# A change to a kernel

A Trainium2 kernel in raw Bass. Each change is traced through the code before it is run; then its result is given, and at the end why.

## The inputs

From the reference program:

~~~python
kernel_name = 'mk_hybrid_d1_jaxref_r8_5a811f'
~~~

The reference program's inputs, by name, type and shape:

~~~text
L0_attn_a_u: float32 [16, 256, 128]
L0_attn_a_w_in: float32 [128, 384]
L0_attn_a_b_in: float32 [384]
L0_attn_a_sf_w: float32 [384, 3]
L0_attn_a_sf_b: float32 [384]
L0_attn_a_f_w1: float32 [3, 64]
L0_attn_a_f_b1: float32 [64]
L0_attn_a_freq1: float32 [64]
L0_attn_a_f_w2: float32 [64, 64]
L0_attn_a_f_b2: float32 [64]
L0_attn_a_freq2: float32 [64]
L0_attn_a_f_w3: float32 [64, 64]
L0_attn_a_f_b3: float32 [64]
L0_attn_a_freq3: float32 [64]
L0_attn_a_f_wout: float32 [64, 128]
L0_attn_a_filt_bias: float32 [128]
L0_attn_a_w_out: float32 [128, 128]
L0_attn_a_b_out: float32 [128]
L0_attn_b_w_attn: float32 [128, 384]
L0_attn_b_w_proj: float32 [128, 128]
L0_ffn_gate_w: float32 [128, 8]
L0_ffn_sh_gate: float32 [128, 256]
L0_ffn_sh_up: float32 [128, 256]
L0_ffn_sh_down: float32 [256, 128]
L0_ffn_rt_gate: float32 [8, 128, 256]
L0_ffn_rt_up: float32 [8, 128, 256]
L0_ffn_rt_down: float32 [8, 256, 128]
~~~

## The kernel

This version passes the check below. Parts that the changes do not touch are left out, as marked.

~~~python
from contextlib import ExitStack
import numpy as np
import concourse.bass as bass
from concourse import mybir
F32 = mybir.dt.float32
BF16 = mybir.dt.bfloat16
I32 = mybir.dt.int32
U32 = mybir.dt.uint32
ALU = mybir.AluOpType
ACT = mybir.ActivationFunctionType
AX = mybir.AxisListType
P = 128
B, L, D = 16, 256, 128
TILES = B * L // P
PAIR = 4
PAIRS = TILES // PAIR
PT = PAIR * P
NF = 512
TAU = NF // P
SB = L // P
FB = NF // 2 // P
ORDER = 64
E = 8
# ... lines 24 to 26 left out
RING = 4
RT = -(-(TILES + E - 1) // RING) * RING
# ... lines 29 to 34 left out
ROUND = 1.5 * 2.0 ** 23
TWO_PI_HI = 6.28125
TWO_PI_LO = 2 * np.pi - TWO_PI_HI
PI_BELOW = 3.1415925
def packed(columns):
    at, where = 0, {}
# ... lines 41 to 51 left out
FILTER, FILTER_N = packed([("f_w2", ORDER), ("f_w3", ORDER), ("f_wout", D), ("f_vectors", 6)])
def shape_constants():
# ... lines 54 to 58 left out
    decay = np.exp(-t[:, None] * rates[None]) + 0.05
# ... lines 60 to 63 left out
    dft = np.stack([cos, sin], 1)
# ... lines 65 to 78 left out
def wait(eng, sem, value):
    if not isinstance(value, int) or value > 0:
        eng.wait_ge(sem, value)
def hybrid_block(nc, x, weights, filter_weights, f_w1, filt_bias, b_out, rt_gate, rt_up, rt_down,
                 tables, positions, out, phases=4):
    with ExitStack() as ctx:
# ... lines 85 to 88 left out
        bank = [ctx.enter_context(nc.psum_tensor(f"bank{i}", [P, 512], F32)) for i in range(8)]
# ... lines 90 to 102 left out
        decay = table("decay", "p (t d) -> p t d", t=TAU)
        dft = table("dft", "p (t c f) -> p t c f", t=TAU, c=2)
# ... lines 105 to 109 left out
        taps = weight("taps", "p (g k) -> p g k", g=3)
        b_in_sb, sf_b_sb = weight("b_in"), weight("sf_b")
        shared_gate, shared_up = weight("sh_gate"), weight("sh_up")
        shared_down = weight("sh_down", "p (i d) -> p i d", i=IB)
        f_w2_sb, f_w3_sb, f_wout_sb, f_vec = (filter_sb[:, a:b] for a, b in FILTER.values())
        positions_sb = sb("positions_sb", [3, NF])
        f_w1_sb = sb("f_w1_sb", [3, ORDER])
        filt_bias_row = sb("filt_bias_row", [1, D])
# ... lines 118 to 133 left out
        x_loaded = [sem(f"x_loaded{n}") for n in range(3)]
        filter_loaded = sem("filter_loaded")
        tables_loaded = [sem(f"tables_loaded{n}") for n in range(3)]
        weights_loaded = sem("weights_loaded")
# ... lines 138 to 141 left out
        class Norm:
            def __init__(self, name, n):
# ... lines 144 to 151 left out
                self.copied = sem(f"{name}_copied")
# ... lines 153 to 156 left out
        def norm_stats(dve, ln, k, added=None):
            n = ln.n
            if added is not None:
                dve.wait_ge(added, k + 1)
            wait(dve, ln.aggr, k)
            hold_vector(dve)
            for j in range(n):
                dve.bn_stats(stats[:, j, :], residual[:, bass.ds(k * n + j, 1), :]).then_inc(ln.bn, 1)
            dve.wait_ge(ln.bn, n * (k + 1))
            wait(dve, ln.normed, n * k)
            hold_vector(dve)
            for j in range(n):
                last = dve.bn_aggr(step_stats[:, j, :], stats[:, j, :])
            last.then_inc(ln.aggr, 1)
        def norm_rstd(pool, ln, k):
            n = ln.n
            pool.wait_ge(ln.aggr, k + 1)
            pool.tensor_tensor(step_rstd[:, 0:n], step_stats[:, 0:n, 1], eps_tile[:, 0:n], ALU.add).then_inc(ln.eps, 1)
            pool.wait_ge(ln.eps, k + 1)
            pool.tensor_tensor(step_rstd[:, 0:n], step_rstd[:, 0:n], neg_half[:, 0:n], ALU.pow).then_inc(ln.rstd, 1)
        def norm_apply(dve, ln, k):
            n = ln.n
            dve.wait_ge(ln.rstd, k + 1)
            wait(dve, ln.turned, k)
            for j in range(n):
                t = bass.ds(k * n + j, 1)
                dve.tensor_scalar(normed[:, j, :], residual[:, t, :], step_stats[:, j, 0:1], step_rstd[:, j:j + 1],
                                  ALU.subtract, ALU.mult).then_inc(ln.normed, 1)
        def keep_stats(dve, ln, tiles, k, added):
            at = k * tiles
# ... lines 187 to 189 left out
            for j in range(tiles):
                dve.bn_stats(stats[:, j, :], residual[:, bass.ds(at + j, 1), :]).then_inc(ln.bn, 1)
# ... lines 192 to 200 left out
        def norm_turn(pe, ln, k, into):
            n = ln.n
            pe.wait_ge(ln.normed, n * (k + 1))
            wait(pe, ln.copied, k)
# ... lines 205 to 207 left out
        ln_c = Norm("conv_ln", PAIR)
        spectrum = sb("spectrum", [P, 3, FB, D])
        filter_h = sb("filter_h", [ORDER, NF])
        filter_a = sb("filter_a", [ORDER, NF])
        filter_r = sb("filter_r", [ORDER, NF])
        filter_k = sb("filter_k", [P, TAU, D])
        conv_bias = sb("conv_bias", [P, 3])
        conv_edge = sb("conv_edge", [P, 3, 2])
        edge_tmp = sb("edge_tmp", [P, 3, 2])
# ... lines 217 to 222 left out
        flt = sem("flt")
        flt_pe = sem("flt_pe")
        flt_act = sem("flt_act")
        edges_made = sem("edges_made")
# ... lines 227 to 233 left out
        c_value_copied = sem("c_value_copied")
# ... lines 235 to 264 left out
        cmp_e = sb("cmp_e", [P, RT, E - 1])
        tile_expert_f = sb("tile_expert_f", [P, RT])
        tile_expert = sb("tile_expert", [P, RT], I32)
# ... lines 268 to 270 left out
        row_in = sb("row_in", [P, RING, D])
        row_in_t = sb("row_in_t", [P, RING, P])
        row_silu = sb("row_silu", [P, RING, I])
        row_act = sb("row_act", [P, RING, I])
        row_act_t = sb("row_act_t", [P, RING, IB, P])
        row_out = sb("row_out", [P, RING, D])
        normed_all = wide[:]
        class Experts:
            def __init__(self, name, stat_steps):
# ... lines 280 to 294 left out
                self.row_in = [s(f"row_in{r}") for r in range(RING)]
# ... lines 296 to 301 left out
                self.act_copied = s("act_copied")
                self.row_down = s("row_down")
                self.row_out = s("row_out")
                self.row_stored = [s(f"row_stored{r}") for r in range(RING)]
# ... lines 306 to 314 stand in the diff
            steps = n_items // ring
            last_whole = steps - 1 - -(-most // ring)
            def body(i, limit=None):
                for r in range(ring):
                    for lead, part in parts:
                        if limit is None or ring * i + r + lead < limit:
                            part(i + (r + lead) // ring, (r + lead) % ring)
            body(0)
            with eng.Fori(1, last_whole + 1) as i:
# ... lines 324 to 329 stand in the diff
        qk = silu_sh
        q_by_head = prod[:].rearrange("p (r a) (b t) -> p r (a b) t", r=2, b=2)
        v_aug = sb("v_aug", [P, 2, AT, HEADS, HC])
        scores_odd = sb("scores_odd", [P, AT * HEADS * P])
# ... lines 334 to 370 left out
        filter_loads = [(filter_sb[:], filter_weights), (positions_sb[:], positions), (f_w1_sb[:], f_w1),
                        (filt_bias_row[:], filt_bias.rearrange("(a d) -> a d", a=1))]
        table_parts = (0, TABLES["decay"][1], TABLES["inverse_dft"][1], TABLES_N)
# ... lines 374 to 377 left out
        def routed_io(sp, m):
            def load(i, r):
                wait(sp, m.row_turned, RING * i + r - RING + 1)
                sp.dma_start(row_in[:, r, :], sorted_rows[bass.ds((RING * i + r) * P, P), :]
                             ).then_inc(m.row_in[r], 16)
            sp.wait_ge(m.sent, 16 * TILES)
# ... lines 384 to 389 stand in the diff
            a, b = table_parts[1:3]
            sp.dma_start(tables_sb[:, a:b], tables[:, a:b]).then_inc(tables_loaded[1], 16)
            for dst, src in expert_loads:
                sp.dma_start(dst, src).then_inc(loaded_experts, 16)
            sp.wait_ge(const_made, 7)
            sp.dma_start(sorted_rows.rearrange("(t p) d -> p t d", p=P),
                         zeros[:, 0:D].unsqueeze(1).to_broadcast([P, RT, D])).then_inc(zero_rows_stored, 16)
            if phases >= 2:
                routed_io(sp, moe[0])
            if phases >= 4:
                routed_io(sp, moe[1])
            if phases in (1, 3):
                sp.wait_ge(c_added if phases == 1 else a_added, PAIRS if phases == 1 else B)
            for k in range(PAIRS):
                if phases in (2, 4):
                    sp.wait_ge(moe[phases // 2 - 1].summed, k + 1)
                sp.dma_start(out_v[:, k * PAIR:(k + 1) * PAIR, :], residual[:, k * PAIR:(k + 1) * PAIR, :]
                             ).then_inc(stored, 16)
            sp.wait_ge(stored, 16 * PAIRS)
            sp.wait_ge(zero_rows_stored, 16)
            sp.wait_ge(loaded_experts, 16 * len(expert_loads))
            sp.wait_ge(tables_loaded[2], 16)
# ... lines 412 to 417 left out
        def fetch_rows(pool, m):
            for r in range(RING):
                pool.wait_ge(m.row_stored[r], 16 * (RT // RING))
# ... lines 421 to 424 left out
        def experts_pool(pool, m):
            pool.wait_ge(m.ln.kept, m.stat_steps)
            pool.tensor_tensor(rstd[:], mean_var[:, :, 1], eps_tile[:], ALU.add).then_inc(m.ln.eps, 1)
# ... lines 428 to 432 left out
        def _(pool):
# ... lines 434 to 437 left out
            pool.memset(v_aug[:], 0.0).then_inc(const_made, 1)
            pool.memset(state[:], 0.0).then_inc(const_made, 1)
            pool.memset(eps_tile[:], LN_EPS).then_inc(const_made, 1)
            pool.wait_ge(const_made, 7)
# ... lines 442 to 447 stand in the diff
                pool.tensor_tensor(spect_y[:, 0, :], prod[:, 0, :], prod[:, 1, :], ALU.subtract).then_inc(c_spect, 1)
                pool.wait_ge(c_prod, 4 * k + 4)
                pool.tensor_tensor(spect_y[:, 1, :], prod[:, 2, :], prod[:, 3, :], ALU.add).then_inc(c_spect, 1)
            def out_bias(k):
                pool.wait_ge(ln_c.normed, PAIR * (k + 1))
                here = residual[:, bass.ds(k * PAIR, PAIR), :]
# ... lines 454 to 469 stand in the diff
            if phases < 3:
                return
            def clear_future(t):
                def part(i, r):
                    b = 2 * i + r
                    for n in range(2):
                        pool.wait_ge(a_copied, 4 * b + 2 * t + n + 1)
                        wait(pool, a_cleared, 4 * b + 2 * t + n - 3)
                        hold_gpsimd(pool, 2 * t + n)
                        s = scores[r][:, t, (2 * n + 1) * GROUPS:(2 * n + 2) * GROUPS, :]
                        pool.affine_select(out=s, in_=s, compare_op=ALU.is_ge, fill=0.0, base=0,
                                           pattern=[[0, GROUPS], [1, P]], channel_multiplier=-1).then_inc(a_cleared, 1)
                return part
            pipelined(pool, [(4, lambda i, r: norm_rstd(pool, ln_a, 2 * i + r)), (2, clear_future(0)),
# ... lines 484 to 487 left out
        def mm(pe, out_, lhsT, rhs, start=True, stop=True, **kw):
            return pe.matmul(out_, lhsT, rhs, start=start, stop=stop, **kw)
        def experts_pe(pe, m):
            def turn(i, r):
                k = 2 * i + r
                pe.wait_ge(m.ln.normed, PAIR * (k + 1))
                wait(pe, m.ln.copied, k - 1)
# ... lines 495 to 497 left out
            def gate(i, r):
                k = 2 * i + r
                pe.wait_ge(m.ln.copied, k + 1)
                for j in range(PAIR):
                    last = mm(pe, bank[1][:, bass.ds((k * PAIR + j) * E, E)], normed_t[:, j * P:(j + 1) * P],
                              gate_sb)
                last.then_inc(m.logits, 1)
            pipelined(pe, [(1, turn), (0, gate)], PAIRS, 2)
            pe.wait_ge(m.route, 7)
            all_chosen = chosen_b[:].rearrange("p t e -> p (t e)")
            mm(pe, bank[2][:, 0:TILES * E], before_b[:], all_chosen)
            mm(pe, bank[3][:, 0:TILES * E], ones_b[:], all_chosen).then_inc(m.counted, 1)
            def up(i, r):
                k = 2 * i + r
                pe.wait_ge(m.kept, k + 1)
                for b in range(IB):
                    wait(pe, m.act, IB * (k - 1) + b + 1)
                    mm(pe, bank[4 + b][:], shared_gate[:, b * P:(b + 1) * P], normed_all[:, bass.ds(k * PT, PT)])
                    mm(pe, bank[6 + b][:], shared_up[:, b * P:(b + 1) * P], normed_all[:, bass.ds(k * PT, PT)]
                       ).then_inc(m.up, 1)
            def down(i, r):
# ... lines 519 to 521 left out
                for j in range(PAIR):
                    for b in range(IB):
                        last = mm(pe, bank[1][:, j * P:(j + 1) * P], act_sh[:, r, b, j * P:(j + 1) * P],
# ... lines 525 to 527 left out
            pipelined(pe, [(1, up), (0, down)], PAIRS, 2)
# ... lines 529 to 531 left out
            def expert_of(i, r):
                return pe.value_load(tile_expert[0:1, bass.ds(RING * i + r, 1)], min_val=0, max_val=E - 1)
            def expert_columns(e, at, n):
                return experts[:, bass.ds(e * WE + at, n)]
# ... lines 536 to 538 left out
            def row_up(i, r):
                e = up_expert[0]
                pe.wait_ge(m.row_copied, RING * i + r + 1)
                mm(pe, bank[2 + r][:], row_in_t[:, r, :], expert_columns(e, 0, 2 * I)).then_inc(m.row_up, 1)
            def act_turn(i, r):
                pe.wait_ge(m.row_act, RING * i + r + 1)
# ... lines 545 to 547 left out
            def row_down(i, r):
                e = expert_of(i, r)
                pe.wait_ge(m.act_copied, RING * i + r + 1)
                wait(pe, m.row_out, RING * i + r)
                for b in range(IB):
                    last = mm(pe, bank[7][:, 0:D], row_act_t[:, r, b, :], expert_columns(e, 2 * I + b * D, D),
                              start=(b == 0), stop=(b == IB - 1))
                last.then_inc(m.row_down, 1)
            pe.wait_ge(m.route, 8)
            pe.wait_ge(m.added, PAIRS)
# ... lines 558 to 592 stand in the diff
            def forward(k):
                pe.wait_ge(c_value_copied, k + 1)
                wait(pe, c_prod, 4 * k)
                v = value_t[:].rearrange("p (b s) d -> p s b d", s=SB)
                for c in range(2):
                    for f in range(FB):
                        o = bank[4 + c][:, f * 2 * D:(f + 1) * 2 * D].rearrange("p (b d) -> p b d", b=2)
                        for s in range(SB):
                            last = mm(pe, o, dft[:, s, c, f * P:(f + 1) * P], v[:, s, :, :],
                                      start=(s == 0), stop=(s == SB - 1))
                    last.then_inc(c_forward, 1)
            def inverse(k):
                pe.wait_ge(c_spect, 2 * k + 2)
                wait(pe, c_gated, k)
                y = spect_y[:].rearrange("p c (f b d) -> p c f b d", f=FB, b=2)
                for b in range(2):
                    for c in range(2):
                        for f in range(FB):
                            last = mm(pe, bank[6][:, b * L:(b + 1) * L], y[:, c, f, b, :], inverse_dft[:, c, f, :],
                                      start=(c == 0 and f == 0), stop=(c == 1 and f == FB - 1))
                last.then_inc(c_inverse, 1)
            def project_out(k):
                pe.wait_ge(c_gated, k + 1)
                wait(pe, c_added, k)
                for j in range(PAIR):
# ... lines 618 to 645 stand in the diff
            pe.wait_ge(const_made, 9)
            pe.wait_ge(tables_loaded[2], 16)
            experts_pe(pe, moe[0])
            if phases < 3:
# ... lines 650 to 653 left out
            def att_project(i, r):
                b = 2 * i + r
                pe.wait_ge(ln_a.copied, b + 1)
                wait(pe, a_relu, b)
                mm(pe, bank[1][:, 0:L], w_attn_sb[:, 0:D], normed_t[:, 0:L])
                mm(pe, bank[1][:, L:2 * L], w_attn_sb[:, D:2 * D], normed_t[:, 0:L]).then_inc(a_proj, 1)
                for t in range(AT):
                    last = mm(pe, bank[0][:, t * D:(t + 1) * D], normed_t[:, t * P:(t + 1) * P],
# ... lines 662 to 668 left out
            def att_scores(t):
                def part(i, r):
                    b = 2 * i + r
                    pe.wait_ge(a_by_head, b + 1)
                    for g in range(GROUPS):
                        wait(pe, a_copied if g % 2 else a_masked, 4 * b + 2 * t + g // 2)
                        rows_g = slice(32 * g, 32 * g + 32)
                        mm(pe, bank[4 + g % 2][:].rearrange("p (h q) -> p h q", h=GROUPS),
                           qk[rows_g, r, L + t * P:L + (t + 1) * P], q_by_head[rows_g, r, :, t * P:(t + 1) * P]
                           ).then_inc(a_score, 1)
                return part
            def att_state(i, r):
# ... lines 681 to 683 left out
                mm(pe, bank[3][:, 2 * P:2 * P + HEADS * HV].rearrange("p (h e) -> p h e", e=HV), k_tok[:],
# ... lines 685 to 702 left out
            def att_y_back(t):
                def part(i, r):
                    b = 2 * i + r
                    pe.wait_ge(a_y_rows, b + 1)
                    wait(pe, a_y, 2 * b + t)
                    for g in range(GROUPS):
                        last = pe.transpose(bank[2][:, g * P:(g + 1) * P], y_rows[:, t, g, :], ident)
                    last.then_inc(a_y_back, 1)
# ... lines 711 to 734 left out
        def experts_act(act, m):
            def keep(i, r):
# ... lines 737 to 740 left out
                copy(act, normed_t[:], bank[2 * r][:]).then_inc(m.ln.copied, 1)
            pipelined(act, [(0, keep)], PAIRS, 2)
# ... lines 743 to 746 left out
            with act.Fori(0, PAIRS) as k:
# ... lines 748 to 751 left out
            def row_copy(i, r):
                act.wait_ge(m.row_turned, RING * i + r + 1)
                wait(act, m.row_up, RING * i + r - RING + 1)
                copy(act, row_in_t[:, r, :], bank[0][:, 0:P]).then_inc(m.row_copied, 1)
            def row_silu_(i, r):
                act.wait_ge(m.row_up, RING * i + r + 1)
                wait(act, m.row_act, RING * i + r - RING + 1)
                act.activation(row_silu[:, r, :], bank[2 + r][:, 0:I], ACT.Silu).then_inc(m.row_silu, 1)
            def act_copy(i, r):
                act.wait_ge(m.act_turned, RING * i + r + 1)
                wait(act, m.row_down, RING * i + r - RING + 1)
                copy(act, row_act_t[:, r, :, :].rearrange("p b t -> p (b t)"), bank[6][:, 0:I]
                     ).then_inc(m.act_copied, 1)
            def row_store(i, r):
                act.wait_ge(m.row_out, RING * i + r + 1)
                act.dma_start(sorted_out[bass.ds((RING * i + r) * P, P), :], row_out[:, r, :]
                              ).then_inc(m.row_stored[r], 16)
# ... lines 769 to 775 stand in the diff
            act.dma_start(b_out_all[:], b_out.rearrange("(a d) -> a d", a=1).to_broadcast([P, D])
# ... lines 777 to 785 stand in the diff
                copy(act, normed_t[:], bank[0][:]).then_inc(ln_c.copied, 1)
            def copy_value(k):
                act.wait_ge(c_value_turned, k + 1)
                wait(act, c_forward, 2 * k)
                copy(act, value_t[:].rearrange("p j d -> p (j d)"), bank[0][:]).then_inc(c_value_copied, 1)
            def tap2(k):
                act.wait_ge(c_proj, k + 1)
                for g in range(3):
                    if g:
                        wait(act, c_value, k)
                        dst = conv_xv[:, g - 1, :]
                    else:
# ... lines 798 to 811 stand in the diff
            if phases < 3:
                return
            def att_normed(i, r):
                b = 2 * i + r
                act.wait_ge(ln_a.turned, b + 1)
                wait(act, a_vproj, b)
                copy(act, normed_t[:, 0:L], bank[0][:, 0:L]).then_inc(ln_a.copied, 1)
# ... lines 819 to 845 left out
            def att_scores_copy(t):
                def part(i, r):
                    b = 2 * i + r
                    for n in range(2):
                        g = 2 * n + 1
                        act.wait_ge(a_score, AT * GROUPS * b + t * GROUPS + g + 1)
                        wait(act, a_y_mm, b - 1)
                        copy(act, scores[r][:, t, g * GROUPS:(g + 1) * GROUPS, :].rearrange("p h q -> p (h q)"),
                             bank[5][:]).then_inc(a_copied, 1)
# ... lines 855 to 872 left out
        def experts_dve(dve, m):
            dve.wait_ge(m.ln.rstd, 1)
            def apply_kept(i, r):
                k = 2 * i + r
                wait(dve, m.ln.turned, k - 1)
                for j in range(PAIR):
                    t = bass.ds(k * PAIR + j, 1)
                    dve.tensor_scalar(normed_of[r][:, j, :], residual[:, t, :], mean_var[:, t, 0], rstd[:, t],
                                      ALU.subtract, ALU.mult).then_inc(m.ln.normed, 1)
# ... lines 882 to 888 left out
            def then(ins):
                step[0] += 1
                ins.then_inc(m.route, 1)
# ... lines 892 to 901 left out
        def route_rest(dve, m, step, then, bc):
            dve.wait_ge(m.counted, 1)
            tmp = sem_steps
            def t2(ins):
                tmp[1] += 1
                ins.then_inc(tmp[0], 1)
# ... lines 908 to 930 left out
            t2(dve.tensor_tensor(best[:], rstd[:], score[:], ALU.mult))
            if m is moe[0]:
                dve.wait_ge(zero_rows_stored, 16)
        def experts_main(dve, m):
            def gate_up(i, r):
                k = 2 * i + r
                for b in range(IB):
                    dve.wait_ge(m.silu, IB * k + b + 1)
                    wait(dve, m.down, k - 1)
                    dve.tensor_tensor(act_sh[:, r, b, :], silu_sh[:, b, :], bank[6 + b][:], ALU.mult
                                      ).then_inc(m.act, 1)
            def add_shared(i, r):
# ... lines 943 to 945 left out
                dve.tensor_tensor(here, here, bank[1][:].rearrange("p (j d) -> p j d", j=PAIR), ALU.add
                                  ).then_inc(m.added, 1)
            def scale_rows(i, r):
                k = 2 * i + r
                for j in range(PAIR):
                    t = bass.ds(k * PAIR + j, 1)
                    dve.tensor_scalar(rows[:, t, :], residual[:, t, :], mean_var[:, t, 0], best[:, t],
                                      ALU.subtract, ALU.mult).then_inc(m.rows, 1)
# ... lines 954 to 956 left out
            pipelined(dve, [(3, scale_rows), (1, gate_up), (0, add_shared_after)], PAIRS, 2)
            def row_gate_up(i, r):
                dve.wait_ge(m.row_silu, RING * i + r + 1)
                wait(dve, m.act_turned, RING * i + r - RING + 1)
                dve.tensor_tensor(row_act[:, r, :], row_silu[:, r, :], bank[2 + r][:, I:2 * I], ALU.mult).then_inc(m.row_act, 1)
            def row_result(i, r):
                dve.wait_ge(m.row_down, RING * i + r + 1)
                wait(dve, m.row_stored[r], 16 * i)
                dve.tensor_copy(row_out[:, r, :], bank[7][:, 0:D]).then_inc(m.row_out, 1)
            pipelined(dve, [(2, row_gate_up), (0, row_result)])
        def add_routed(dve, m, k, n):
            dve.wait_ge(m.back, 16 * TILES)
            here, got = (a[:, bass.ds(k * n, n), :] for a in (residual, rows))
            dve.tensor_tensor(here, here, got, ALU.add).then_inc(m.summed, 1)
# ... lines 971 to 1024 stand in the diff
                for g in range(3):
                    dve.wait_ge(c_tap2, 3 * k + g + 1)
                    dst = seqs(conv_xv[:, g - 1, :] if g else gates[:, bass.ds(k * PT, PT)])
                    src = seqs(bank[1 + g][:])
                    dve.tensor_tensor(dst[:, :, 0:2], dst[:, :, 0:2],
                                      conv_edge[:, g, :].unsqueeze(1).to_broadcast([P, 2, 2]), ALU.add
                                      ).then_inc(c_edge, 1)
                    dve.wait_ge(c_edge, 3 * k + g + 1)
                    dve.scalar_tensor_tensor(dst[:, :, 1:L], src[:, :, 0:L - 1], taps[:, g, 1:2], dst[:, :, 1:L],
                                             ALU.mult, ALU.add).then_inc(c_tap1, 1)
                    dve.wait_ge(c_tap1, 3 * k + g + 1)
                    dve.scalar_tensor_tensor(dst[:, :, 2:L], src[:, :, 0:L - 2], taps[:, g, 0:1], dst[:, :, 2:L],
                                             ALU.mult, ALU.add).then_inc(c_conv, 1)
                dve.wait_ge(c_conv, 3 * k + 3)
                wait(dve, c_value_turned, k)
                dve.tensor_tensor(value_c[:], conv_xv[:, 0, :], conv_xv[:, 1, :], ALU.mult).then_inc(c_value, 1)
            def products(k):
                wait(dve, c_spect, 2 * k)
                for n, (c, part) in enumerate(((0, 0), (1, 1), (1, 2), (0, 1))):
                    dve.wait_ge(c_forward, 2 * k + c + 1)
                    dve.tensor_tensor(
                        prod[:, n, :].rearrange("p (f b d) -> p f b d", f=FB, b=2),
                        bank[4 + c][:].rearrange("p (f b d) -> p f b d", f=FB, b=2),
                        spectrum[:, part, :, :].unsqueeze(2).to_broadcast([P, FB, 2, D]), ALU.mult).then_inc(c_prod, 1)
            def gate(k):
                dve.wait_ge(c_inverse, k + 1)
                wait(dve, c_out, k)
                dve.tensor_tensor(gated[:], bank[6][:], gates[:, bass.ds(k * PT, PT)], ALU.mult).then_inc(c_gated, 1)
            def add_conv(k):
                dve.wait_ge(c_out, k + 1)
                dve.wait_ge(c_bias, k + 1)
                here = residual[:, bass.ds(k * PAIR, PAIR), :]
                dve.tensor_tensor(here, here, bank[7][:].rearrange("p (j d) -> p j d", j=PAIR), ALU.add
# ... lines 1058 to 1090 stand in the diff
            dve.wait_ge(tables_loaded[2], 16)
            dve.wait_ge(const_made, 9)
            def experts_vector(m):
                route_rest(dve, m, *experts_dve(dve, m))
# ... lines 1095 to 1097 left out
            if phases < 3:
                with dve.Fori(0, PAIRS) as k:
                    add_routed(dve, moe[0], k, PAIR)
                return
            def att_in(i, r):
                b = 2 * i + r
                add_routed(dve, moe[0], b, AT)
                norm_stats(dve, ln_a, b, moe[0].summed)
            def att_feature_sum(i, r):
# ... lines 1107 to 1109 left out
                dve.scalar_tensor_tensor(qk[:, r, :], att_exp, 1.0, att_relu, ALU.min, ALU.add).then_inc(a_qk, 1)
            def att_mask(t):
                def part(i, r):
                    b = 2 * i + r
                    for n in range(2):
                        g = 2 * n
                        dve.wait_ge(a_score, AT * GROUPS * b + t * GROUPS + g + 1)
                        wait(dve, a_y_mm, b - 1)
                        dve.tensor_tensor(scores[r][:, t, g * GROUPS:(g + 1) * GROUPS, :],
                                          bank[4][:].rearrange("p (h q) -> p h q", h=GROUPS),
                                          causal.unsqueeze(1).to_broadcast([P, GROUPS, P]), ALU.mult
                                          ).then_inc(a_masked, 1)
                return part
            def att_state(i, r):
# ... lines 1124 to 1126 left out
                dve.tensor_tensor(state[:, r, :, 0:HV],
                                  bank[3][:, 2 * P:2 * P + HEADS * HV].rearrange("p (h e) -> p h e", e=HV),
                                  own_head.rearrange("p (h e) -> p h e", e=HV), ALU.mult).then_inc(a_state, 1)
            def att_divide(t):
                def part(i, r):
                    b = 2 * i + r
                    dve.wait_ge(a_y_back, 2 * b + t + 1)
                    y = bank[2][:].rearrange("p (h e) -> p h e", e=HC)
                    here = den[:, t * HEADS:(t + 1) * HEADS]
                    wait(dve, a_y, 2 * b + t - 1)
                    dve.tensor_scalar(here, y[:, :, HD], ATT_EPS, None, ALU.add).then_inc(a_den, 1)
                    dve.wait_ge(a_den, 4 * b + 2 * t + 1)
                    dve.reciprocal(here, here).then_inc(a_den, 1)
                    dve.wait_ge(a_den, 4 * b + 2 * t + 2)
                    wait(dve, a_y_turned, b)
                    dve.tensor_tensor(att_y[:, t, :].rearrange("p (h e) -> p h e", e=HD), y[:, :, 0:HD],
                                      here.unsqueeze(2).to_broadcast([P, HEADS, HD]), ALU.mult).then_inc(a_y, 1)
# ... lines 1144 to 1160 left out
FLT_LAYER = 6
FLT_K = 3 * FLT_LAYER + 2
FLT_SPECTRUM = FLT_K + 5
# ... lines 1164 to 1196 left out
~~~

## The check

Each version is built for the chip and then run in the instruction-level simulator with its race detector on. The run must end, and the outputs must be finite and agree with the reference within bounds. A version can fail by a data race, a semaphore race, a deadlock, NaN or inf, wrong values, a read of memory that it has not written, or a refusal by the build. The simulator fills memory that was never written with NaN and refuses most reads of bytes that still belong to an earlier tile.

## Change 1, to the kernel above

~~~diff
--- before.py
+++ after.py
@@ -306,9 +306,11 @@
                 self.back = s("back")
                 self.summed = s("summed")
         moe = [Experts("moe0", PAIRS), Experts("moe1", B)]
-        def pipelined(eng, parts, n_items=RT, ring=RING):
+        def pipelined(eng, parts, n_items=RT, ring=RING, before=None):
             most = max(lead for lead, _ in parts)
             for n in range(-most, 0):
+                if before and n in before:
+                    before[n]()
                 for lead, part in parts:
                     if n + lead >= 0:
                         part((n + lead) // ring, (n + lead) % ring)
@@ -324,6 +326,8 @@
                 body(i)
             for i in range(last_whole + 1, steps):
                 body(i, n_items)
+        def each(part):
+            return lambda i, r: part(i)
         AT = 2
         ln_a = Norm("att_ln", AT)
         att_exp, att_relu = conv_xv[:, 0, :], conv_xv[:, 1, :]
@@ -384,6 +388,7 @@
             pipelined(sp, [(0, load)])
         @block.sync
         def _(sp):
+            sp.dma_start(*filter_loads[0]).then_inc(filter_loaded, 16)
             for n in range(3):
                 a, b = x_parts[n:n + 2]
                 sp.dma_start(residual[:, a:b, :], x_v[:, a:b, :]).then_inc(x_loaded[n], 16)
@@ -442,6 +447,8 @@
             pool.memset(v_aug[:].rearrange("p r t h e -> p (r t h) e")[:, :, HD:HV], 1.0).then_inc(const_made, 1)
             pool.affine_select(out=before_b[:], in_=ones_b[:], compare_op=ALU.is_gt, fill=0.0, base=0,
                                pattern=[[1, P]], channel_multiplier=-1).then_inc(const_made, 1)
+            def norm_rstd_c(k):
+                norm_rstd(pool, ln_c, k)
             def spectrum_sums(k):
                 wait(pool, c_inverse, k)
                 pool.wait_ge(c_prod, 4 * k + 2)
@@ -454,16 +461,7 @@
                 pool.tensor_tensor(here, here, b_out_all[:].rearrange("p (a d) -> p a d", a=1).to_broadcast(
                     [P, PAIR, D]), ALU.add).then_inc(c_bias, 1)
             pool.wait_ge(weights_loaded, 32)
-            norm_rstd(pool, ln_c, 0)
-            norm_rstd(pool, ln_c, 1)
-            out_bias(0)
-            with pool.Fori(0, PAIRS - 2) as k:
-                spectrum_sums(k)
-                norm_rstd(pool, ln_c, k + 2)
-                out_bias(k + 1)
-            spectrum_sums(PAIRS - 2)
-            out_bias(PAIRS - 1)
-            spectrum_sums(PAIRS - 1)
+            pipelined(pool, [(3, each(norm_rstd_c)), (2, each(out_bias)), (1, each(spectrum_sums))], PAIRS, 1)
             if phases < 2:
                 return
             experts_pool(pool, moe[0])
@@ -558,35 +556,37 @@
             pipelined(pe, [(2, load_expert), (0, act_turn), (2, row_up), (3, row_turn), (0, row_down)])
         @block.tensor
         def _(pe):
-            pe.wait_ge(filter_loaded, 16 * len(filter_loads))
-            mm(pe, bank[0][0:ORDER, :], f_w1_sb[:], positions_sb[:]).then_inc(flt_pe, 1)
-            for n, w in enumerate((f_w2_sb, f_w3_sb)):
-                pe.wait_ge(flt_act, n + 1)
-                mm(pe, bank[0][0:ORDER, :], w, filter_h[:]).then_inc(flt_pe, 1)
-            pe.wait_ge(flt_act, 3)
-            for t in range(TAU):
-                last = mm(pe, bank[1][:, t * D:(t + 1) * D], filter_h[:, t * P:(t + 1) * P], f_wout_sb)
-            last.then_inc(flt_pe, 1)
-            pe.wait_ge(flt, FLT_K)
-            pe.wait_ge(tables_loaded[0], 16)
-            pe.wait_ge(tables_loaded[1], 16)
-            pe.wait_ge(weights_loaded, 32)
-            for c in range(2):
-                for f in range(FB):
-                    at = (c * FB + f) * D
-                    for t in range(TAU):
-                        last = mm(pe, bank[2][:, at:at + D], dft[:, t, c, f * P:(f + 1) * P], filter_k[:, t, :],
-                                  start=(t == 0), stop=(t == TAU - 1))
-            last.then_inc(flt_pe, 1)
+            def filter_network():
+                pe.wait_ge(filter_loaded, 16 * len(filter_loads))
+                mm(pe, bank[4][0:ORDER, :], f_w1_sb[:], positions_sb[:]).then_inc(flt_pe, 1)
+                for n, w in enumerate((f_w2_sb, f_w3_sb)):
+                    pe.wait_ge(flt_act, n + 1)
+                    mm(pe, bank[4][0:ORDER, :], w, filter_h[:]).then_inc(flt_pe, 1)
+                pe.wait_ge(flt_act, 3)
+                for t in range(TAU):
+                    last = mm(pe, bank[5][:, t * D:(t + 1) * D], filter_h[:, t * P:(t + 1) * P], f_wout_sb)
+                last.then_inc(flt_pe, 1)
+            def filter_spectrum():
+                pe.wait_ge(flt, FLT_K)
+                pe.wait_ge(tables_loaded[1], 16)
+                for c in range(2):
+                    for f in range(FB):
+                        at = (c * FB + f) * D
+                        for t in range(TAU):
+                            last = mm(pe, bank[6][:, at:at + D], dft[:, t, c, f * P:(f + 1) * P], filter_k[:, t, :],
+                                      start=(t == 0), stop=(t == TAU - 1))
+                last.then_inc(flt_pe, 1)
             def project(k):
                 pe.wait_ge(ln_c.copied, k + 1)
+                if isinstance(k, int) and k == 0:
+                    pe.wait_ge(weights_loaded, 32)
                 wait(pe, c_conv, 3 * k)
                 for g in range(3):
                     last = mm(pe, bank[1 + g][:], w_in_sb[:, g * D:(g + 1) * D], normed_t[:])
                 last.then_inc(c_proj, 1)
             def turn_value(k):
                 pe.wait_ge(c_value, k + 1)
-                pe.wait_ge(ln_c.copied, k + 1)
+                pe.wait_ge(ln_c.copied, min(k + 2, PAIRS) if isinstance(k, int) else k + 2)
                 for j in range(PAIR):
                     last = pe.transpose(bank[0][:, j * P:(j + 1) * P], value_c[:, j * P:(j + 1) * P], ident)
                 last.then_inc(c_value_turned, 1)
@@ -618,28 +618,16 @@
                     last = mm(pe, bank[7][:, j * P:(j + 1) * P], gated[:, j * P:(j + 1) * P], w_out_sb)
                 last.then_inc(c_out, 1)
             def conv_turn(k):
-                wait(pe, c_value_copied, k)
+                wait(pe, c_value_copied, k - 1)
                 norm_turn(pe, ln_c, k, bank[0])
-            pe.wait_ge(flt, FLT_SPECTRUM)
-            conv_turn(0)
-            project(0)
-            turn_value(0)
-            conv_turn(1)
-            forward(0)
-            project(1)
-            inverse(0)
-            with pe.Fori(1, PAIRS - 1) as k:
-                turn_value(k)
-                conv_turn(k + 1)
-                forward(k)
-                project_out(k - 1)
-                project(k + 1)
-                inverse(k)
-            turn_value(PAIRS - 1)
-            forward(PAIRS - 1)
-            project_out(PAIRS - 2)
-            inverse(PAIRS - 1)
-            project_out(PAIRS - 1)
+            def first_turn():
+                pe.wait_ge(tables_loaded[0], 16)
+            def spectrum_first():
+                filter_spectrum()
+                pe.wait_ge(flt, FLT_SPECTRUM)
+            pipelined(pe, [(1, each(turn_value)), (2, each(project)), (0, each(inverse)), (1, each(forward)),
+                           (0, each(project_out)), (3, each(conv_turn))], PAIRS, 1,
+                      {-3: first_turn, -2: filter_network, -1: spectrum_first})
             if phases < 2:
                 return
             pe.wait_ge(loaded_experts, 16 * len(expert_loads))
@@ -769,7 +757,7 @@
             pipelined(act, [(1, act_copy), (3, row_silu_), (4, row_copy), (0, row_store)])
         @block.scalar
         def _(act):
-            for dst, src in filter_loads:
+            for dst, src in filter_loads[1:]:
                 act.dma_start(dst, src).then_inc(filter_loaded, 16)
             act.dma_start(tables_sb[:, 0:table_parts[1]], tables[:, 0:table_parts[1]]).then_inc(tables_loaded[0], 16)
             act.dma_start(weights_sb[:], weights).then_inc(weights_loaded, 16)
@@ -777,9 +765,11 @@
                           ).then_inc(weights_loaded, 16)
             a, b = table_parts[2:4]
             act.dma_start(tables_sb[:, a:b], tables[:, a:b]).then_inc(tables_loaded[2], 16)
-            for n in range(3):
-                act.wait_ge(flt, FLT_LAYER * (n + 1))
-                act.activation(filter_h[:], filter_r[:], ACT.Sin).then_inc(flt_act, 1)
+            def filter_sines():
+                for n in range(3):
+                    act.wait_ge(flt, FLT_LAYER * (n + 1))
+                    act.activation(filter_h[:], filter_r[:], ACT.Sin).then_inc(flt_act, 1)
+                act.wait_ge(edges_made, 4)
             def copy_normed(k):
                 act.wait_ge(ln_c.turned, k + 1)
                 wait(act, c_proj, k)
@@ -798,14 +788,8 @@
                         dst = gates[:, bass.ds(k * PT, PT)]
                     act.activation(dst, bank[1 + g][:], ACT.Identity, bias=conv_bias[:, g:g + 1],
                                    scale=taps[:, g, 2:3]).then_inc(c_tap2, 1)
-            act.wait_ge(edges_made, 4)
-            copy_normed(0)
-            tap2(0)
-            with act.Fori(0, PAIRS - 1) as k:
-                copy_value(k)
-                copy_normed(k + 1)
-                tap2(k + 1)
-            copy_value(PAIRS - 1)
+            pipelined(act, [(1, each(copy_value)), (2, each(tap2)), (3, each(copy_normed))], PAIRS, 1,
+                      {-2: filter_sines})
             if phases < 2:
                 return
             experts_act(act, moe[0])
@@ -971,54 +955,51 @@
         sem_steps = [sem("router_steps"), 0]
         @block.vector
         def _(dve):
-            dve.wait_ge(x_loaded[0], 16)
-            norm_stats(dve, ln_c, 0)
-            norm_apply(dve, ln_c, 0)
-            dve.wait_ge(x_loaded[1], 16)
-            norm_stats(dve, ln_c, 1)
-            dve.wait_ge(weights_loaded, 32)
-            es = [0]
-            def edge_step(ins):
-                es[0] += 1
-                ins.then_inc(edges_made, 1)
-                dve.wait_ge(edges_made, es[0])
-            edge_step(dve.tensor_tensor(conv_edge[:, :, 0], taps[:, :, 0], taps[:, :, 1], ALU.add))
-            edge_step(dve.tensor_tensor(conv_bias[:], conv_edge[:, :, 0], taps[:, :, 2], ALU.add))
-            edge_step(dve.tensor_tensor(conv_bias[:], conv_bias[:], b_in_sb, ALU.mult))
-            edge_step(dve.tensor_tensor(conv_bias[:], conv_bias[:], sf_b_sb, ALU.add))
-            edge_step(dve.tensor_copy(conv_edge[:, :, 1], taps[:, :, 0]))
-            edge_step(dve.tensor_tensor(edge_tmp[:], conv_edge[:], b_in_sb.unsqueeze(2).to_broadcast([P, 3, 2]),
-                                        ALU.mult))
-            edge_step(dve.tensor_scalar(conv_edge[:], edge_tmp[:], -1.0, None, ALU.mult))
             fs = [0]
             def flt_step(ins):
                 fs[0] += 1
                 ins.then_inc(flt, 1)
                 dve.wait_ge(flt, fs[0])
-            for n in range(3):
-                dve.wait_ge(flt_pe, n + 1)
-                flt_step(dve.tensor_scalar(filter_a[:], bank[0][0:ORDER, :], f_vec[:, 2 * n:2 * n + 1],
-                                           f_vec[:, 2 * n + 1:2 * n + 2], ALU.add, ALU.mult))
-                flt_step(dve.tensor_scalar(filter_r[:], filter_a[:], float(1 / (2 * np.pi)), ROUND, ALU.mult, ALU.add))
-                flt_step(dve.tensor_scalar(filter_r[:], filter_r[:], ROUND, None, ALU.subtract))
-                flt_step(dve.scalar_tensor_tensor(filter_a[:], filter_r[:], -TWO_PI_HI, filter_a[:], ALU.mult, ALU.add))
-                flt_step(dve.scalar_tensor_tensor(filter_a[:], filter_r[:], -float(TWO_PI_LO), filter_a[:],
-                                                  ALU.mult, ALU.add))
-                flt_step(dve.tensor_scalar(filter_r[:], filter_a[:], PI_BELOW, -PI_BELOW, ALU.min, ALU.max))
-                assert fs[0] == FLT_LAYER * (n + 1)
-            dve.wait_ge(flt_pe, 4)
-            dve.wait_ge(tables_loaded[0], 16)
-            flt_step(dve.tensor_tensor(filter_k[:], bank[1][:].rearrange("p (t d) -> p t d", t=TAU), decay, ALU.mult))
-            flt_step(dve.tensor_tensor(filter_k[0:1, 0, :], filter_k[0:1, 0, :], filt_bias_row[:], ALU.add))
-            assert fs[0] == FLT_K
-            dve.wait_ge(flt_pe, 5)
-            half = FB * D
-            for part, src in ((0, 0), (1, 1), (2, 0)):
-                flt_step(dve.tensor_copy(spectrum[:, part, :, :].rearrange("p f d -> p (f d)"),
-                                         bank[2][:, src * half:(src + 1) * half]))
-            flt_step(dve.tensor_copy(spectrum[0:1, 2, 0, :], bank[2][0:1, half:half + D]))
-            flt_step(dve.memset(spectrum[0:1, 1, 0, :], 0.0))
-            assert fs[0] == FLT_SPECTRUM
+            def filter_layers():
+                for n in range(3):
+                    dve.wait_ge(flt_pe, n + 1)
+                    flt_step(dve.tensor_scalar(filter_a[:], bank[4][0:ORDER, :], f_vec[:, 2 * n:2 * n + 1],
+                                               f_vec[:, 2 * n + 1:2 * n + 2], ALU.add, ALU.mult))
+                    flt_step(dve.tensor_scalar(filter_r[:], filter_a[:], float(1 / (2 * np.pi)), ROUND, ALU.mult, ALU.add))
+                    flt_step(dve.tensor_scalar(filter_r[:], filter_r[:], ROUND, None, ALU.subtract))
+                    flt_step(dve.scalar_tensor_tensor(filter_a[:], filter_r[:], -TWO_PI_HI, filter_a[:], ALU.mult, ALU.add))
+                    flt_step(dve.scalar_tensor_tensor(filter_a[:], filter_r[:], -float(TWO_PI_LO), filter_a[:],
+                                                      ALU.mult, ALU.add))
+                    flt_step(dve.tensor_scalar(filter_r[:], filter_a[:], PI_BELOW, -PI_BELOW, ALU.min, ALU.max))
+                    assert fs[0] == FLT_LAYER * (n + 1)
+                dve.wait_ge(weights_loaded, 32)
+                es = [0]
+                def edge_step(ins):
+                    es[0] += 1
+                    ins.then_inc(edges_made, 1)
+                    dve.wait_ge(edges_made, es[0])
+                edge_step(dve.tensor_tensor(conv_edge[:, :, 0], taps[:, :, 0], taps[:, :, 1], ALU.add))
+                edge_step(dve.tensor_tensor(conv_bias[:], conv_edge[:, :, 0], taps[:, :, 2], ALU.add))
+                edge_step(dve.tensor_tensor(conv_bias[:], conv_bias[:], b_in_sb, ALU.mult))
+                edge_step(dve.tensor_tensor(conv_bias[:], conv_bias[:], sf_b_sb, ALU.add))
+                edge_step(dve.tensor_copy(conv_edge[:, :, 1], taps[:, :, 0]))
+                edge_step(dve.tensor_tensor(edge_tmp[:], conv_edge[:], b_in_sb.unsqueeze(2).to_broadcast([P, 3, 2]),
+                                            ALU.mult))
+                edge_step(dve.tensor_scalar(conv_edge[:], edge_tmp[:], -1.0, None, ALU.mult))
+            def filter_to_spectrum():
+                dve.wait_ge(flt_pe, 4)
+                dve.wait_ge(tables_loaded[0], 16)
+                flt_step(dve.tensor_tensor(filter_k[:], bank[5][:].rearrange("p (t d) -> p t d", t=TAU), decay, ALU.mult))
+                flt_step(dve.tensor_tensor(filter_k[0:1, 0, :], filter_k[0:1, 0, :], filt_bias_row[:], ALU.add))
+                assert fs[0] == FLT_K
+                dve.wait_ge(flt_pe, 5)
+                half = FB * D
+                for part, src in ((0, 0), (1, 1), (2, 0)):
+                    flt_step(dve.tensor_copy(spectrum[:, part, :, :].rearrange("p f d -> p (f d)"),
+                                             bank[6][:, src * half:(src + 1) * half]))
+                flt_step(dve.tensor_copy(spectrum[0:1, 2, 0, :], bank[6][0:1, half:half + D]))
+                flt_step(dve.memset(spectrum[0:1, 1, 0, :], 0.0))
+                assert fs[0] == FLT_SPECTRUM
             def short_conv(k):
                 def seqs(ap):
                     return ap.rearrange("p (b t) -> p b t", b=2)
@@ -1058,33 +1039,15 @@
                                   ).then_inc(c_added, 1)
             def conv_stats(k):
                 keep_stats(dve, moe[0].ln, PAIR, k, c_added)
-            short_conv(0)
-            norm_apply(dve, ln_c, 1)
-            products(0)
-            short_conv(1)
-            gate(0)
-            dve.wait_ge(x_loaded[2], 16)
-            norm_stats(dve, ln_c, 2)
-            with dve.Fori(1, PAIRS - 2) as k:
-                norm_apply(dve, ln_c, k + 1)
-                products(k)
-                add_conv(k - 1)
-                conv_stats(k - 1)
-                short_conv(k + 1)
-                gate(k)
-                norm_stats(dve, ln_c, k + 2)
-            norm_apply(dve, ln_c, PAIRS - 1)
-            products(PAIRS - 2)
-            add_conv(PAIRS - 3)
-            conv_stats(PAIRS - 3)
-            short_conv(PAIRS - 1)
-            gate(PAIRS - 2)
-            products(PAIRS - 1)
-            add_conv(PAIRS - 2)
-            gate(PAIRS - 1)
-            conv_stats(PAIRS - 2)
-            add_conv(PAIRS - 1)
-            conv_stats(PAIRS - 1)
+            def conv_stats_in(k):
+                if isinstance(k, int):
+                    dve.wait_ge(x_loaded[min(k, 2)], 16)
+                norm_stats(dve, ln_c, k)
+            def conv_apply(k):
+                norm_apply(dve, ln_c, k)
+            pipelined(dve, [(3, each(conv_stats_in)), (3, each(conv_apply)), (2, each(short_conv)), (0, each(gate)),
+                            (1, each(products)), (0, each(add_conv)), (0, each(conv_stats))], PAIRS, 1,
+                      {-2: filter_layers, -1: filter_to_spectrum})
             if phases < 2:
                 return
             dve.wait_ge(c_added, PAIRS)
~~~

### Trace

1. The diff in order.
 - `pipelined` gains `before`, called at negative trips, and `each` drops `r`.
 - SP issues `filter_loads[0]` on `filter_loaded`; ACT issues the other three.
 - Pool: `norm_rstd`, `out_bias` and `spectrum_sums` move into `pipelined` with leads 3, 2, 1.
 - PE: the filter matmuls move from banks 0, 1, 2 to 4, 5, 6 inside closures. The `weights_loaded` wait moves into `project(0)`. `turn_value` waits `ln_c.copied` k+2 (at most 8), and `conv_turn` waits `c_value_copied` k-1.
 - ACT: the sines and the edge wait become a hook.
 - DVE: filter, edges, stats, apply, conv, gate, products, add and keep are reordered.

2. Trip arithmetic. TILES = 16*256/128 = 32, so PAIRS = 8. With ring 1 and most 3, `last_whole` = 8-1-3 = 4. The trips are -3, -2, -1, `body(0)`, Fori i=1..4, then 5, 6, 7 with limit 8. A lead-3 part reaches item 7 at i=4 and is skipped from 5 on; a lead-1 part reaches 7 at i=6. Every item runs once on each engine. `(n+lead)//1` is an int before the loop, and `i + lead` is an expression inside it.

3. Filter load: can two issuing engines upset the semaphore? The only printed waits are for `16 * len(filter_loads)` = 64, which needs all four DMAs of 16. No partial count is used, so completion order does not matter. The Trainium skill's DMA page says completion is known only at the full count, and 64 is the full count here. `f_vec` and `filt_bias_row` are read by DVE after `flt_pe`, which follows that wait.

4. Trip -3. DVE waits `x_loaded[0]`, runs stats(0), then apply(0) waits `rstd` 1. Pool passes `weights_loaded` 32 and runs rstd(0). PE waits `tables_loaded[0]`, and `conv_turn(0)` waits normed 4. Removed waits: the PE once had tables 0 and 1 before its first transpose; now only 0. The column of `ident` is in lines left out, so that is not decided by print. ACT copies bank 0, giving copied 1.

5. Trip -2. PE layer 1 writes bank 4, flt_pe 1. DVE makes flt 6, ACT Sin makes flt_act 1, and PE writes bank 4 again. That write follows DVE's read through flt and flt_act. Three layers end at flt 18, then bank 5 and flt_pe 4. ACT waits edges_made 4; DVE produces those after `weights_loaded`. PE project(0) gives c_proj 1. DVE stats(1) waits `x_loaded[1]`, apply(1) needs rstd 2 and turned 1, and short_conv(0) needs tap2(0). PE `conv_turn(1)` waits copied 1 and normed 8. ACT copies it after c_proj 1. No cycle appears.

6. Trip -1. DVE waits flt_pe 4 and makes flt 20 (FLT_K = 18+2); PE waits 20 and `tables_loaded[1]`, writes bank 6, flt_pe 5; DVE makes 25 and PE waits 25. Then turn_value(0) waits c_value 1 and copied 2, both given in trip -2. project(1) waits c_conv 3. forward(0) writes banks 4 and 5 after flt 25, so DVE's filter reads of 4, 5 and 6 are finished. conv_turn(2) waits c_value_copied 1. Pool runs rstd(2), out_bias(1), sums(0), which waits c_prod 4.

7. Bank 0. Its PE order is turn(0), turn(1), value(0), turn(2), value(1), turn(3). value(k) follows turn(k+1), so it needs copied k+2: present. turn(k) follows value(k-2), so it needs c_value_copied k-1: present. At k=7 the value is min(9, 8) = 8; in the Fori the largest k is 5, asking 7. All are reachable.

8. Middle trip i=2. PE: value(3) needs c_value 4, from short_conv(3) of DVE trip 1; project(4) needs c_conv 12, same source; inverse(2) needs c_spect 6, from sums(2) of Pool trip 1; forward(3) needs copy_value(3), first in ACT's trip; project_out(2) needs gate(2); conv_turn(5) needs apply(5). DVE: stats(5) is free, and apply(5) needs rstd 6 and turned 5 (conv_turn(4), PE trip 1). Pool's rstd(5) is first in its trip, after sums(2), whose products(2) ran in DVE trip 1. short_conv(4) needs tap2(4), which needs project(4), and c_value_turned 4 from value(3). gate(2) needs inverse(2), and products(3) needs forward(3). PE's project_out comes after forward, matching DVE's gate before add_conv. The order is acyclic.

9. Last trips. i=5: value(6), project(7), inverse(5), forward(6), project_out(5). i=7: inverse(7) needs sums(7), made at Pool trip 6; then project_out(7) and add_conv(7), giving c_added 8. Every engine ends.

10. Single buffers. `step_stats` and `step_rstd`: stats(k) waits normed 4k before bn_aggr, and Pool writes rstd(k) only after aggr k+1, so apply(k-1) is finished. `normed`: turned k. `normed_t`: copy_normed waits c_proj k. `value_c`: c_value_turned. `conv_xv`: tap2 waits c_value k. `prod`: c_spect. `spect_y`: c_inverse. `gated`: c_out. Banks 1-3: c_conv 3k; bank 6: c_gated; bank 7: c_added. These hold for every k. `out_bias(k)` writes residual only after normed 4(k+1), and add_conv waits c_bias k+1.

11. Input slices: x_loaded[2] is waited at stats(2), before the Fori takes over at k=4; `body(0)` and trip -1 are ints. The `x_parts` bounds are left out, but pairs 0, 1 and the rest had the same waits before.

12. New neighbours on DVE: conv_stats(i) is now directly followed by norm_stats(i+4), and both use `stats`. Could the new bn_stats overwrite what the kept bn_aggr reads? `wait(dve, ln.aggr, k)` names ln_c only and does not cover it. Formerly short_conv's own waits stood between them. `hold_vector(dve)` stands directly before the write; its body and keep_stats' tail are left out. The Trainium skill's vector page describes DVE as draining after each op, and its caution is about read-after-write, while this is write-after-read. The printed lines show no failure, but this is the thinnest point. In the other direction, norm_apply's rstd wait separates norm_stats from keep_stats.

13. Legality: the filter outputs are 64 x 512 and 128 x 512 fp32, one 2 KiB bank each. Operands are as before and no space grows.

14. Weighing: the semaphore graph closes, counts 18, 20, 25 and 64 agree, and the moved banks are drained before reuse. The riskiest new accesses are `stats` under norm_stats after keep_stats, whose tail is left out, and bank 0 under turn_value, closed by copied k+2. The forecast is a pass.

Verdict before the run: it passes the check (chance of passing: 77 in 100).

### Result

The version passed the check.

## Why change 1 passed

A near version deadlocked:

~~~text
DeadlockException: Deadlock detected!
simulate(): machine quiescent with 18 timeline(s) still parked — deadlock:
  core 0 I-223: parked on SemWait { wait: SyncWait { sync_type: semaphore, id: 113, ant_name: Some("conv_ln_aggr"), wait_mode: sem_ge_imm, wait_value: Some(3), wait_reg: None }, receive_overhead_ns: 35 }
  core 0 I-3977: parked on SemWait { wait: SyncWait { sync_type: semaphore, id: 118, ant_name: Some("conv_ln_turned"), wait_mode: sem_ge_imm, wait_value: Some(2), wait_reg: None }, receive_overhead_ns: 4 }
[cut]
~~~

From that version to this one:

~~~diff
--- before.py
+++ after.py
@@ -619,5 +619,5 @@
                 last.then_inc(c_out, 1)
             def conv_turn(k):
-                wait(pe, c_value_copied, k)
+                wait(pe, c_value_copied, k - 1)
                 norm_turn(pe, ln_c, k, bank[0])
             def first_turn():
~~~

The tightest place is bank 0, where PE alternates `conv_turn` and `turn_value`. In the new PE order `conv_turn(k)` comes last in trip k-3, and the latest value turned by then is k-2. `wait(pe, c_value_copied, k - 1)` therefore asks for exactly the copies of values 0 to k-2, so bank 0 is drained before it is overwritten and nothing later is demanded. In the other direction, `turn_value(k)` waits for `ln_c.copied` k+2, capped at `PAIRS`, because `conv_turn(k+1)` precedes it.

The near version asked for `c_value_copied` k. In trip -2, `conv_turn(1)` then waits for 1. That count comes from `copy_value(0)`, which needs `turn_value(0)`, which PE issues only in trip -1, so PE blocks itself.

The message fits. `conv_ln_turned` stays at 1, so a wait for 2 parks, likely ACT's `copy_normed(1)`. PE never reaches `filter_spectrum`, so DVE likely stops at `dve.wait_ge(flt_pe, 5)` before `norm_stats` for 2. `conv_ln_aggr` stays at 2, and Pool's `norm_rstd` for 2, which waits for 3, likely gives the other parked entry. The deciding rule comes from the code: a wait must not need an increment that depends on a later instruction of the same in-order stream.

On a chip. No chip run of this version is shown, and a pass in the simulator leaves that open.

The trace in hindsight. The forecast was right. Step 7 decided it: it listed PE's bank 0 order and derived both k+2 and k-1, the second being the value whose alternative deadlocked. The pass settles, for the simulator, two doubts that rested on left-out lines: the place of `ident` in the tables (step 4), and `stats` between `keep_stats` and `norm_stats`, where the body of `hold_vector` and the tail of `keep_stats` are not printed (step 12).

To carry over. When a hand-ordered schedule becomes a pipelined one with leads, recompute each wait on a shared PSUM bank from the new order on the issuing engine: it must cover the last use before it and must not need one the engine issues afterwards.
